# A change to a kernel

A Trainium2 kernel in raw Bass. Each change is traced through the code before it is run; then its result is given, and at the end why.

## The inputs

The reference program's inputs, by name, type and shape:

~~~text
x: float32 [32, 128, 128]
ctx_1024: float32 [32, 77, 128]
mask_Bx1xSxS2_ff1: float32 [32, 1, 128, 77]
L0_attn_Wq: float32 [128, 128]
L0_attn_Wk: float32 [128, 128]
L0_attn_Wv: float32 [128, 128]
L0_attn_Wo: float32 [128, 128]
L0_attn_gn_weight: float32 [128]
L0_attn_gn_bias: float32 [128]
L0_xattn_wq_w: float32 [128, 128]
L0_xattn_wq_b: float32 [128]
L0_xattn_wk_w: float32 [128, 128]
L0_xattn_wk_b: float32 [128]
L0_xattn_wv_w: float32 [128, 128]
L0_xattn_wv_b: float32 [128]
L0_xattn_wo_w: float32 [128, 128]
L0_xattn_wo_b: float32 [128]
L0_ffn_ln1_g: float32 [128]
L0_ffn_ln1_b: float32 [128]
L0_ffn_attn_w: float32 [128, 128]
L0_ffn_ln2_g: float32 [128]
L0_ffn_ln2_b: float32 [128]
L0_ffn_gate_w: float32 [8, 128]
L0_ffn_gate_proj: float32 [8, 512, 128]
L0_ffn_up_proj: float32 [8, 512, 128]
L0_ffn_down_proj: float32 [8, 128, 512]
L1_attn_W_write: float32 [128, 128]
L1_attn_W_read: float32 [128, 128]
L1_attn_decay: float32 []
L1_attn_log_alpha: float32 []
L1_xattn_Wq: float32 [128, 128]
L1_xattn_Wk: float32 [128, 128]
L1_xattn_Wv: float32 [128, 128]
L1_xattn_Wp: float32 [128, 128]
L1_xattn_bp: float32 [128]
L1_xattn_lq1: float32 [4]
L1_xattn_lk1: float32 [4]
L1_xattn_lq2: float32 [4]
L1_xattn_lk2: float32 [4]
L1_xattn_subln_w: float32 [8]
L1_ffn_Wg: float32 [8, 128]
L1_ffn_W1: float32 [8, 256, 128]
L1_ffn_W2: float32 [8, 128, 256]
L1_ffn_W3: float32 [8, 256, 128]
~~~

## The kernel

This version passes the check below. Parts that the changes do not touch are left out, as marked.

~~~python
import math
from contextlib import ExitStack
import concourse.bass as bass
import numpy as np
from concourse import mybir
F32 = mybir.dt.float32
ALU = mybir.AluOpType
ACT = mybir.ActivationFunctionType
AX = mybir.AxisListType
RMAX = bass.bass_isa.ReduceOp.max
P = 128
STOP = 6
class Engines:
# ... lines 14 to 16 left out
        self.queue = {e: [] for e in self.ORDER}
        self.progress, self.count, self.last = {}, {}, {}
    def sem(self, name):
        return self.ctx.enter_context(self.nc.semaphore(name))
    def stage(self, name):
        for e in self.ORDER[1:]:
            self.progress[e] = self.sem(f"{name}_{e}_done")
            self.count[e] = 0
    def do(self, engine, what, *waits, tell=True):
        step = [[w for w in waits if w is not None], what, None, 1]
        self.queue[engine].append(step)
        if not tell:
            return None
        self.count[engine] += 1
        step[2] = self.progress[engine]
        token = (self.progress[engine], self.count[engine])
        self.last[engine] = token
        return token
    def dma(self, engine, name, out, in_, *waits, **how):
        s = self.sem(f"{name}_landed")
        self.queue[engine].append([[w for w in waits if w is not None],
                                   lambda e: e.dma_start(out, in_, **how), s, 16])
        return (s, 16)
    def wait(self, engine, *waits):
        self.queue[engine].append([[w for w in waits if w is not None], None, None, 0])
    def join(self):
        ends = dict(self.last)
        for e in self.ORDER:
            self.wait(e, *[t for f, t in ends.items() if f != e])
    def emit(self, block):
        def body(name):
            def run(eng):
                seen = {}
                for waits, what, s, by in self.queue[name]:
# ... lines 51 to 63 left out
def build(nc, D, out):
    NB, S, C = D["x_tok"].shape[1], D["x_T"].shape[2], D["x_T"].shape[0]
    SK = D["ctx_T"].shape[2]
    GB = 4
    NG = NB // GB
    GN = GB * S
    EPS = 1e-5
    NE0, I0 = D["gate_T"].shape[1], D["gate_T"].shape[2]
    NE1, I1 = D["w1_T"].shape[1], D["w1_T"].shape[2]
    CAP = NB * S // NE1
    NEG = 1e9
    with ExitStack() as ctx:
        def sb(name, shape, dt=F32, scope=ctx):
            return scope.enter_context(nc.sbuf_tensor(name, shape, dt))
        E = Engines(nc, ctx)
        do = E.do
        ps = ctx.enter_context(nc.psum_tensor("ps", [P, 8, 512], F32))
        x_tok = sb("x_tok_sb", [P, NB, C])
        x_Tp = sb("x_T_sb", [P, NB * S + 8])
        x_T = x_Tp[:, 8:].rearrange("p (b t) -> p b t", b=NB)
# ... lines 84 to 88 left out
        rows = sb("rows_sb", [P, 3, P])
        gates = sb("gates_sb", [P, 2, 8])
        lams = sb("lams_sb", [P, 4, D["lams"].shape[2]])
        n_mats = D["mats"].shape[1]
        mats = sb("mats_sb", [P, n_mats, P])
        picks = sb("picks_sb", [P, D["picks"].shape[1]])
# ... lines 95 to 97 left out
        rstd = sb("rstd", [P, NB])
        minus_half = sb("minus_half", [P, P])
        EW = max(2 * NE0 * I0 + NE0 * I0, 2 * NE1 * I1 + NE1 * I1)
        expert_w = sb("expert_w", [P, EW])
        PJ = {n: i for i, n in enumerate(PROJ)}
# ... lines 103 to 109 stand in the diff
                for h in range(2)]
# ... lines 111 to 116 stand in the diff
        l_decay = E.dma("sync", "decay", decay_T[:, :, :], D["decay"])
# ... lines 118 to 123 stand in the diff
        gate_T = expert_w[:, 0:n0].rearrange("p (e i) -> p e i", e=NE0)
        up_T = expert_w[:, n0:2 * n0].rearrange("p (e i) -> p e i", e=NE0)
        down_T = expert_w[:, 2 * n0:3 * n0].rearrange("p (e k c) -> p e k c", e=NE0, c=C)
        l_moe0 = [E.dma("sync", "gate_T", gate_T, D["gate_T"]), E.dma("sync", "up_T", up_T, D["up_T"]),
# ... lines 128 to 133 stand in the diff
        def group(G):
            return slice(G * GB, (G + 1) * GB)
        def layer_stats(G, ready):
            t = ready
            for b in range(G * GB, (G + 1) * GB):
                t = do("vector", lambda e, b=b: e.bn_stats(stats[:, b, :], x_tok[:, b, :]), ready)
            for b in range(G * GB, (G + 1) * GB):
                t2 = do("vector", lambda e, b=b: e.bn_aggr(mv[:, b, :], stats[:, b, :]), t)
            g = group(G)
            t3 = do("gpsimd", lambda e: e.tensor_scalar(veps[:, g], mv[:, g, 1], EPS, None, ALU.add), t2)
            return do("gpsimd", lambda e: e.tensor_tensor(rstd[:, g], veps[:, g], minus_half[:, 0:GB], ALU.pow),
                      t3, t_half)
        def residual(G, summand, ready, times=1.0):
# ... lines 147 to 150 left out
        def normalize(G, ready, dst=None, *waits):
            dst = x_tok if dst is None else dst
            for i, b in enumerate(range(G * GB, (G + 1) * GB)):
                o = dst[:, b, :] if dst is x_tok else dst[:, i, :]
                t = do("vector", lambda e, b=b, o=o: e.tensor_scalar(
                    o, x_tok[:, b, :], mv[:, b, 0:1], rstd[:, b:b + 1], ALU.subtract, ALU.mult), ready, *waits)
            return t
        def turn(src, bank, *waits):
            for i in range(GB):
                t = do("tensor", lambda e, i=i, tile=src(i): e.transpose(ps[:, bank, i * S:(i + 1) * S], tile, ident),
                       *waits, l_mats, tell=i == GB - 1)
            return t
        def bank4(bank):
            return ps[:, bank, :].rearrange("p (b c) -> p b c", b=GB)
        def renew_xT(G, ready, bank, bank_free):
            t = turn(lambda i: x_tok[:, G * GB + i, :], bank, ready, bank_free)
            return do("scalar", lambda e: e.copy(x_T[:, group(G), :], bank4(bank)), t)
        def output():
# ... lines 169 to 174 stand in the diff
        NH, HD = 8, C // 8
        kT = sb("ret_kT", [P, 2, GN], scope=a_scope)
        qB = sb("ret_qB", [P, 2, 2, GN], scope=a_scope)
        vB = sb("ret_v", [P, 2, GB, 4, 2, 32], scope=a_scope)
        t_zero = do("gpsimd", lambda e: e.memset(vB[:, :, :, :, :, :], 0.0))
        aT = sb("ret_aT", [P, 3, 2, 2, S], scope=a_scope)
        yT = sb("ret_yT", [P, NB, S], scope=a_scope)
# ... lines 182 to 190 left out
        def ret_project(G, which):
# ... lines 192 to 204 left out
            else:
                for i in range(GB):
                    t = do("tensor", lambda e, i=i: e.matmul(ps[:, 7, i * S:(i + 1) * S], x_T[:, G * GB + i, :],
                                                             W("ret_v"), start=True, stop=True),
                           free7, tell=i == GB - 1)
                for i in range(GB):
                    flat = vB[:, s, i, :, :, :].rearrange("p g j c -> p g (j c)")
                    dst = bass.AP(tensor=flat.tensor, offset=flat.offset,
                                  ap=[list(flat.ap[0]), [64, 4], [48, 2], [1, HD]])
                    src = ps[:, 7, i * C:(i + 1) * C].rearrange("p (g j d) -> p g j d", g=4, d=HD)
# ... lines 215 to 231 left out
        def ret_values(u):
            b, h = divmod(u, 2)
            G, i = divmod(b, GB)
            bank = 4 + G % 2
# ... lines 236 to 247 left out
        def ret_turn(G):
            for b in range(G * GB, (G + 1) * GB):
                t3 = do("vector", lambda e, b=b: e.bn_stats(ystat[:, b, :], yT[:, b, :]), y_copied[G])
# ... lines 251 to 267 left out
        t3 = do("tensor", lambda e: e.matmul(ps[:, 6, 0:NB], headavg, ymv[:, :, 0], start=True, stop=True), t2)
# ... lines 269 to 280 left out
        for G in range(NG + 2):
# ... lines 282 to 298 left out
        def cross_attention(name, differential):
            scope = ExitStack()
            E.stage(name)
            NA = 2 if differential else 1
            NK = 4 * NA
            UH = 8
            VD = 8
            ND, NPB = 4, 6
# ... lines 307 to 339 left out
            def before(tokens, i):
                return tokens[i] if i >= 0 else None
            def project(G, which):
# ... lines 343 to 370 left out
                else:
# ... lines 372 to 376 left out
                    for i in range(GB):
# ... lines 378 to 383 left out
                        else:
                            bias = rows[0:SK, 0, :].rearrange("p (g j d) -> p g j d", g=4, d=VD)
                            free7 = do("vector", lambda e, dst=dst, src=src, bias=bias: e.tensor_tensor(
# ... lines 387 to 431 left out
            def normalizers(w):
# ... lines 433 to 435 left out
                for att in range(NA):
                    u = w * NA + att
                    l = sums[:, G % 2, att, i, 8 * half:8 * half + 8]
                    ts = do("vector", lambda e, u=u, l=l: e.tensor_reduce(l, pS[:, u % NPB, :, :], AX.X, ALU.add),
                            exp_done[u], before(c_done, G - 2))
                c0, c1 = coef[:, w % 2, :], coef[:, 2 + w % 2, :]
# ... lines 442 to 466 left out
            def values(w):
                nonlocal free6
                b, half = divmod(w, 2)
# ... lines 470 to 506 left out
            def context_out(G):
                nonlocal free7
                s = G % 2
                src = cN if differential else cT
                for i in range(GB):
                    t = do("tensor", lambda e, i=i: e.matmul(
                        ps[:, 7, i * C:(i + 1) * C], src[:, s, i * S:(i + 1) * S], W(name + "_o"),
                        start=True, stop=True), c_done[G], free7, tell=i == GB - 1)
                cT_used[s] = cN_used[s] = t
                b = rows[:, (2 if differential else 1):(3 if differential else 2), :].broadcast_to([P, GB, C])
                g = group(G)
                t2 = do("gpsimd", lambda e: e.tensor_tensor(x_tok[:, g, :], x_tok[:, g, :], b, ALU.add),
                        x_done[G], l_rows)
                E.wait("vector", t2)
                free7, pend[G] = residual(G, bank4(7), t)
            def finish(G):
# ... lines 523 to 528 stand in the diff
                neg_lam = sb(name + "_neg_lam", [P, 1], scope=scope)
                sub_w = sb(name + "_sub_w", [P, 1], scope=scope)
                for a in range(2):
                    ta = do("vector", lambda e, a=a: e.tensor_tensor(
                        lw[:, 4 * a:4 * a + 4], lams[:, 2 * a, :], lams[:, 2 * a + 1, :], ALU.mult), l_lams)
                for a in range(2):
                    tb = do("vector", lambda e, a=a: e.tensor_reduce(
                        lw[:, 8 + a:9 + a], lw[:, 4 * a:4 * a + 4], AX.X, ALU.add), ta)
                tc = do("scalar", lambda e: e.activation(lw[:, 10:12], lw[:, 8:10], ACT.Exp), tb)
# ... lines 538 to 550 left out
            for w in range(NW + per + LV):
# ... lines 552 to 564 left out
                if differential and G >= 1 and j == 4 and G - 1 < NG:
                    rms(G - 1)
                if G >= 1 and j == 6 and G - 1 < NG:
                    context_out(G - 1)
                if (G >= 1 and j == 7) and G - 1 < NG:
# ... lines 570 to 615 stand in the diff
            NT = 2 * NB + NE0
            NX = 4
            rows_d = nc.dram_tensor("moe_rows", (NB * S, C), F32, kind="Internal").ap()
            y_d = nc.dram_tensor("moe_y", (2 * NB * S, C), F32, kind="Internal").ap()
            hB = sb("moe_hB", [P, 3, GB, C], scope=scope)
            n1 = sb("moe_n", [P, 2, GB, C], scope=scope)
            n2 = sb("moe_n2", [P, 3, GB, C], scope=scope)
            nT = sb("moe_nT", [P, 2, GB, S], scope=scope)
            tT = sb("moe_tT", [P, 2, GN], scope=scope)
            lg = sb("moe_logits", [P, NB, NE0], scope=scope)
            free = [None] * 8
            xh_done, row_store = [None] * NG, [None] * NG
            l1_done, l2_done, n1_used, nT_used = [None] * NG, [None] * NG, [None] * 2, [None] * 2
            h_done, tT_used, n2_used = [None] * NG, [None] * 2, [None] * 3
            def stats_of(src, G, ready, *waits):
                for i in range(GB):
                    t = do("vector", lambda e, i=i, tile=src(i): e.bn_stats(stats[:, G * GB + i, :], tile), ready, *waits)
                for i in range(GB):
                    t2 = do("vector", lambda e, i=i: e.bn_aggr(mv[:, G * GB + i, :], stats[:, G * GB + i, :]), t)
                g = group(G)
                t3 = do("gpsimd", lambda e: e.tensor_scalar(veps[:, g], mv[:, g, 1], EPS, None, ALU.add), t2)
                return do("gpsimd", lambda e: e.tensor_tensor(rstd[:, g], veps[:, g], minus_half[:, 0:GB],
                                                              ALU.pow), t3, t_half)
            def normal(dst, src, G, ready, *waits):
                for i in range(GB):
                    b = G * GB + i
                    t = do("vector", lambda e, b=b, to=dst(i), tile=src(i): e.tensor_scalar(
                        to, tile, mv[:, b, 0:1], rstd[:, b:b + 1], ALU.subtract, ALU.mult), ready, *waits)
# ... lines 644 to 682 left out
            weight = sb("rt_weight", [P, 2, NB], scope=scope)
# ... lines 684 to 686 left out
            r_scope = ExitStack()
            wk = sb("rt_work", [P, 8, NB, NE0], scope=r_scope)
# ... lines 689 to 691 left out
            hi = sb("rt_hi", [P, 2, NB], scope=r_scope)
            lo = sb("rt_lo", [P, 2, NB], scope=r_scope)
# ... lines 694 to 697 left out
            hotL = sb("rt_hotL", [P, 8, P], mybir.dt.float16, scope=r_scope)
# ... lines 699 to 820 left out
            def before(tokens, i):
                return tokens[i] if i >= 0 else None
            gather_sem = [E.sem(f"gathered{i}") for i in range(NX)]
            scatter_sem = [E.sem(f"scattered{i}") for i in range(NX)]
            def gather(j):
                i = j % NX
                E.queue["gpsimd"].append([
                    [w for w in (t_src, before(xg_used, j - NX), *(row_store if j == 0 else ())) if w],
                    lambda e: e.indirect_dma_start(
                        out=xg[:, i, :], out_offset=None, in_=rows_d,
                        in_offset=bass.IndirectOffsetOnAxis(ap=src_i[:, j:j + 1], axis=0)),
                    gather_sem[i], 16])
                got[j] = (gather_sem[i], 16 * (j // NX + 1))
# ... lines 834 to 863 left out
            def tile_down(j):
# ... lines 865 to 873 left out
                E.queue["gpsimd"].append([[t2, t_dst], lambda e: e.indirect_dma_start(
                    out=y_d, out_offset=bass.IndirectOffsetOnAxis(ap=dst_i[:, j:j + 1], axis=0),
                    in_=yS[:, i, :], in_offset=None, bounds_check=2 * NB * S - 1, oob_is_err=False),
                    scatter_sem[i], 16])
                stored[j] = (scatter_sem[i], 16 * (j // NX + 1))
            for l in l_moe0:
                E.wait("tensor", l)
# ... lines 881 to 897 left out
            E.wait("sync", *stored[-NX:])
            y2 = sb("moe_y2", [P, 3, 2, GB, C], scope=scope)
            fin = [None] * NG
# ... lines 901 to 919 left out
        def memory():
# ... lines 921 to 923 left out
            w1 = expert_w[:, 0:n1].rearrange("p (e i) -> p e i", e=NE1)
            w3 = expert_w[:, n1:2 * n1].rearrange("p (e i) -> p e i", e=NE1)
            w2 = expert_w[:, 2 * n1:3 * n1].rearrange("p (e k c) -> p e k c", e=NE1, c=C)
            l_moe1 = [E.dma("sync", "w1_T", w1, D["w1_T"]), E.dma("sync", "w3_T", w3, D["w3_T"]),
                      E.dma("sync", "w2_T", w2, D["w2_T"])]
            wc = sb("mem_wc", [P, P], scope=scope)
            sm = sb("mem_scalars", [P, 6], scope=scope)
# ... lines 931 to 944 left out
            free = [None] * 8
            s_used, pend = [None] * 2, [None] * NG
            s_ready, v_ready = [None] * NG, [None] * NG
            for G in range(NG + 2):
                if G < NG:
# ... lines 950 to 955 left out
                    for i in range(GB):
                        c0 = 8 + (G * GB + i) * S
# ... lines 958 to 963 left out
                if G >= 1 and G - 1 < NG:
                    g = G - 1
                    s = g % 2
                    for i in range(GB):
                        t = do("tensor", lambda e, i=i, s=s: e.matmul(
                            ps[:, 4 + s, i * C:(i + 1) * C], sM[:, s, i, :], vC[:, s, i, :], start=True, stop=True),
                            s_ready[g], v_ready[g], free[4 + s], tell=i == GB - 1)
                    s_used[s] = t
                    free[4 + s], pend[g] = residual(g, bank4(4 + s), t, 2.0)
                if G >= 2:
                    g = G - 2
                    x_done[g] = normalize(g, pend[g])
            for g in range(NG):
                xT_done[g] = free[6 + g % 2] = renew_xT(g, x_done[g], 6 + g % 2, free[6 + g % 2])
            E.join()
            scope.close()
            return w1, w3, w2, l_moe1
# ... lines 981 to 1071 stand in the diff
            scope.close()
        if STOP >= 2:
            cross_attention("x0", False)
        if STOP >= 3:
            moe_top2()
        if STOP >= 4:
            got = memory()
        if STOP >= 5:
            cross_attention("x1", True)
        if STOP >= 6:
            expert_choice(*got)
        output()
        E.wait("sync", *stores)
# ... lines 1085 to 1088 left out
COLS = ["gn_w", "gn_b", "xq_b", "xk_b", "ln1_g", "ln1_b", "ln2_g", "ln2_b", "subln_w", "decay", "log_alpha"]
def constants(S, C):
    f = np.float32
    gam = (f(1.0) - np.exp(np.linspace(math.log(1 / 32), math.log(1 / 512), 8, dtype=f))).astype(np.float64)
    s, t = np.arange(S)[:, None], np.arange(S)[None, :]
    decay = np.stack([np.where(t >= s, g ** np.maximum(t - s, 0), 0.0) for g in gam], 1).astype(f)
# ... lines 1095 to 1105 stand in the diff
    import concourse.bacc as bacc
    from concourse.bass_utils import run_bass_kernel_spmd
    i = {k: np.asarray(v) for k, v in inputs.items()}
    B, S, C = i["x"].shape
# ... lines 1110 to 1115 stand in the diff
            i["L1_xattn_Wq"][order].T, i["L1_xattn_Wk"][order].T, i["L1_xattn_Wv"].T, i["L1_xattn_Wp"].T]
    rep = lambda v: np.broadcast_to(np.asarray(v).reshape(1, -1), (P, np.asarray(v).size))
    cols = [i["L0_attn_gn_weight"], i["L0_attn_gn_bias"], i["L0_xattn_wq_b"], i["L0_xattn_wk_b"],
            i["L0_ffn_ln1_g"], i["L0_ffn_ln1_b"], i["L0_ffn_ln2_g"], i["L0_ffn_ln2_b"],
            np.tile(i["L1_xattn_subln_w"], 16), rep(i["L1_attn_decay"])[:, 0], rep(i["L1_attn_log_alpha"])[:, 0]]
    chunked = lambda w: w.reshape(w.shape[0], C, -1, P).transpose(3, 0, 2, 1)
    data = {
        "x_tok": i["x"].transpose(1, 0, 2), "x_T": i["x"].transpose(2, 0, 1),
        "ctx_T": i["ctx_1024"].transpose(2, 0, 1), "mask": i["mask_Bx1xSxS2_ff1"][:, 0].transpose(1, 0, 2),
        "proj": np.stack(proj, 1), "cols": np.stack(cols, 1),
        "rows": np.stack([rep(i["L0_xattn_wv_b"]), rep(i["L0_xattn_wo_b"]), rep(i["L1_xattn_bp"])], 1),
        "gates": np.stack([i["L0_ffn_gate_w"].T, i["L1_ffn_Wg"].T], 1),
        "lams": np.stack([rep(i["L1_xattn_" + n]) for n in ("lq1", "lk1", "lq2", "lk2")], 1),
        "gate_T": i["L0_ffn_gate_proj"].transpose(2, 0, 1), "up_T": i["L0_ffn_up_proj"].transpose(2, 0, 1),
# ... lines 1130 to 1136 stand in the diff
    for name, a in data.items():
        a = np.ascontiguousarray(a)
        arrays[name] = a
        D[name] = nc.dram_tensor(name, a.shape, mybir.dt.from_np(a.dtype), kind="ExternalInput").ap()
    out = nc.dram_tensor("out", (S, B, C), F32, kind="ExternalOutput").ap()
    build(nc, D, out)
    r = run_bass_kernel_spmd(nc, [arrays], core_ids=[0])
    return np.ascontiguousarray(r.results[0]["out"].transpose(1, 0, 2))
~~~

## The check

Each version is built for the chip and then run in the instruction-level simulator with its race detector on. The run must end, and the outputs must be finite and agree with the reference within bounds. A version can fail by a data race, a semaphore race, a deadlock, NaN or inf, wrong values, a read of memory that it has not written, or a refusal by the build. The simulator fills memory that was never written with NaN and refuses most reads of bytes that still belong to an earlier tile. The race detector takes semaphore waits and drains, with what follows from them, as order. Queue order serves between TensorE's matmuls and transposes, except in the row-tile case below; on another engine it does not order a compute instruction's write after an earlier compute instruction's read, whatever the distance. It also counts as data races, when nothing orders them, two engines on one PSUM bank and 32-partition quadrant, reads included; two matmuls from different row tiles of one tiling mode into one bank and quadrant; and two Pool instructions in which different Q7 cores both read or both write the same 16 partitions, the cores being counted from each operand's start partition. A wait on an engine's compute instruction covers its earlier compute instructions. Most reads of SBUF or PSUM bytes last written under another tensor's name are refused, padding included.

## Change 1, to the kernel above

~~~diff
--- before.py
+++ after.py
@@ -103,7 +103,7 @@
         CO = {n: i for i, n in enumerate(COLS)}
         W = lambda n: proj[:, PJ[n], :]
         col = lambda n: cols[:, CO[n]:CO[n] + 1]
-        ident, headavg, diffs, causal, below, ones, mean8 = [mats[:, i, :] for i in range(7)]
+        ident, headavg, diffs, causal, below, ones, mean8, same, before16 = [mats[:, i, :] for i in range(9)]
         E.stage("start")
         l_proj = E.dma("sync", "proj", proj[:, :, :], D["proj"])
         l_xT = [E.dma("sync", f"x_T{h}", x_T[:, h * 16:h * 16 + 16, :], D["x_T"][:, h * 16:h * 16 + 16, :])
@@ -111,6 +111,7 @@
         l_picks = E.dma("sync", "picks", picks[:, :], D["picks"])
         l_cols = E.dma("sync", "cols", cols[:, :], D["cols"])
         l_mats = E.dma("sync", "mats", mats[:, :, :], D["mats"])
+        gate_pad = sb("gate_pad_sb", [P, D["gate_pad"].shape[1]])
         iota16 = sb("iota16", [P, P], mybir.dt.float16)
         a_scope = ExitStack()
         decay_T = sb("decay_T", [P, 8, S], scope=a_scope)
@@ -118,6 +119,7 @@
         l_xtok = E.dma("sync", "x_tok", x_tok[:, :, :], D["x_tok"])
         l_ctx = E.dma("sync", "ctx_T", ctx_T[:, :, :], D["ctx_T"])
         l_rows = E.dma("sync", "rows", rows[:, :, :], D["rows"])
+        l_gate_pad = E.dma("sync", "gate_pad", gate_pad[:, :], D["gate_pad"])
         l_gates = E.dma("sync", "gates", gates[:, :, :], D["gates"])
         l_lams = E.dma("sync", "lams", lams[:, :, :], D["lams"])
         n0 = NE0 * I0
@@ -128,6 +130,8 @@
                   E.dma("sync", "down_T", down_T, D["down_T"])]
         iotas = picks[:, 14:14 + P]
         tokens = picks[:, 14 + P:14 + P + NB // 2]
+        expert_of = picks[:, 30 + P:38 + P]
+        powers = picks[:, 38 + P:38 + P + 27]
         t_i16 = do("gpsimd", lambda e: e.tensor_copy(iota16[:, :], iotas), l_picks)
         t_half = do("gpsimd", lambda e: e.memset(minus_half[:, :], -0.5))
         t_pad = do("gpsimd", lambda e: e.memset(x_Tp[:, 0:8], 0.0))
@@ -169,6 +173,9 @@
             for G in range(NG):
                 stores.append(E.dma("sync", f"out{G}", out[:, group(G), :], x_tok[:, group(G), :], x_done[G]))
         stores = []
+        rows_d = nc.dram_tensor("choice_rows", (NB * S, C), F32, kind="Internal").ap()
+        sums_d = nc.dram_tensor("choice_sums", (NB * S, C), F32, kind="Internal").ap()
+        row_store, sum_store = [], []
         x_done = [l_xtok] * NG
         xT_done = [l_xT[G * GB // 16] for G in range(NG)]
         E.stage("retention")
@@ -523,6 +530,10 @@
                 nonlocal free7
                 x_done[G] = normalize(G, pend[G])
                 free7 = xT_done[G] = renew_xT(G, x_done[G], 7, free7)
+                if differential:
+                    for what, to, done in (("rows", rows_d, row_store), ("sums", sums_d, sum_store)):
+                        done.append(E.dma("sync", f"x1_{what}{G}", to[G * GN:(G + 1) * GN, :].rearrange(
+                            "(b t) c -> t b c", b=GB), x_tok[:, group(G), :], x_done[G]))
             if differential:
                 lam_init = 0.8 - 0.6 * math.exp(-0.3 * 4)
                 lw = sb(name + "_lw", [P, 12], scope=scope)
@@ -570,46 +581,6 @@
                     finish(G - 1)
             E.join()
             scope.close()
-        def experts(name, G, src_T, ready, gate, up, down, NE, NI, weight, hS, sG, acc, acc_ready, w_ready, st):
-            NC = NI // P
-            for ex in range(NE):
-                for c in range(NC):
-                    k = st["k"]
-                    st["k"] += 1
-                    bg, bu = (k % 3) * 2, (k % 3) * 2 + 1
-                    tg = do("tensor", lambda e, c=c, ex=ex, bg=bg: e.matmul(
-                        ps[:, bg, :], gate[:, ex, c * P:(c + 1) * P], src_T, start=True, stop=True),
-                        ready, st["free"][bg])
-                    tu = do("tensor", lambda e, c=c, ex=ex, bu=bu: e.matmul(
-                        ps[:, bu, :], up[:, ex, c * P:(c + 1) * P], src_T, start=True, stop=True),
-                        st["free"][bu])
-                    sl = k % 3
-                    st["free"][bg] = ts = do("scalar", lambda e, bg=bg, sl=sl: e.activation(
-                        sG[:, sl, :], ps[:, bg, :], ACT.Silu), tg, st["sg"][sl])
-                    hp = (ex % 2) * NC + c
-                    st["free"][bu] = st["sg"][sl] = th = do("vector", lambda e, bu=bu, sl=sl, hp=hp:
-                        e.tensor_tensor(hS[:, hp, :], sG[:, sl, :], ps[:, bu, :], ALU.mult),
-                        ts, tu, st["h"][ex % 2])
-                if st["todo"]:
-                    st["todo"].pop()()
-                def down_product(ex=ex, th=th):
-                    bank = 6 + st["y"] % 2
-                    st["y"] += 1
-                    for i in range(GB):
-                        for c in range(NC):
-                            t = do("tensor", lambda e, i=i, c=c: e.matmul(
-                                ps[:, bank, i * C:(i + 1) * C], hS[:, (ex % 2) * NC + c, i * S:(i + 1) * S],
-                                down[:, ex, c, :], start=c == 0, stop=c == NC - 1),
-                                th, st["free"][bank], tell=(i == GB - 1 and c == NC - 1))
-                    st["h"][ex % 2] = t
-                    for i in range(GB):
-                        t2 = do("vector", lambda e, i=i: e.scalar_tensor_tensor(
-                            acc[:, i, :], ps[:, bank, i * C:(i + 1) * C], weight(G * GB + i, ex), acc[:, i, :],
-                            ALU.mult, ALU.add), t, acc_ready, w_ready, st["acc"])
-                    st["acc"] = st["free"][bank] = t2
-                st["todo"].append(down_product)
-        def new_state():
-            return {"k": 0, "y": 0, "free": [None] * 8, "sg": [None] * 3, "h": [None] * 2, "todo": [], "acc": None}
         def moe_top2():
             scope = ExitStack()
             E.stage("moe")
@@ -981,91 +952,257 @@
         def expert_choice(w1, w3, w2, l_moe1):
             scope = ExitStack()
             E.stage("choice")
-            NS = NB * NE1
+            JR = P // NE1
+            TW = NB * S // JR
+            BJ = TW // S
             K = 26
-            scS = sb("ch_scores", [P, NE1, NB], scope=scope)
-            wk = sb("ch_work", [P, 6, NE1, NB], scope=scope)
-            sm = sb("ch_small", [P, 16, NE1], scope=scope)
-            half = sb("ch_halves", [P, K + 1], scope=scope)
-            wgt = sb("ch_weights", [P, NE1, NB], scope=scope)
-            hS = sb("ch_h", [P, 4, GN], scope=scope)
-            sG = sb("ch_s", [P, 3, GN], scope=scope)
-            for b in range(NB):
-                t = do("tensor", lambda e, b=b: e.matmul(ps[:, 0, b * 8:b * 8 + 8], x_T[:, b, :], gates[:, 1, :],
-                                                         start=True, stop=True), tell=b == NB - 1)
+            TILES = CAP // P
+            LO, HI = 32, CAP // 32
+            FAR = 3.0e38
+            F16 = mybir.dt.float16
             v = lambda f, *w: do("vector", f, *w)
-            p = lambda f, *w: do("gpsimd", f, *w)
-            a = v(lambda e: e.tensor_copy(scS[:, :, :].rearrange("p e b -> p b e"),
-                                          ps[:, 0, 0:NS].rearrange("p (b e) -> p b e", b=NB)), t)
-            S_ = scS[:, :, :]
-            r_ = lambda i: sm[:, i, :]
-            bc = lambda x: x.unsqueeze(2).broadcast_to([P, NE1, NB])
-            a1 = v(lambda e: e.tensor_reduce(r_(0), S_, AX.X, ALU.max), a)
-            a2 = v(lambda e: e.tensor_reduce(r_(1), S_, AX.X, ALU.max, apply_absolute_value=True), a)
-            m1 = p(lambda e: e.partition_all_reduce(r_(2), r_(0), P, RMAX), a1)
-            m2 = p(lambda e: e.partition_all_reduce(r_(3), r_(1), P, RMAX), a2)
-            lo, hi, mid, mx, big = r_(4), r_(5), r_(6), r_(2), r_(3)
-            a3 = v(lambda e: e.tensor_reduce(sm[:, 7, 0:1], big, AX.X, ALU.max), m2)
-            a4 = v(lambda e: e.tensor_scalar(lo, big, 0.0, sm[:, 7, 0:1], ALU.mult, ALU.subtract), a3)
-            a5 = v(lambda e: e.tensor_scalar(hi, lo, -1.001, 1e-30, ALU.mult, ALU.add), a4)
-            a6 = v(lambda e: e.tensor_scalar(half[:, 0:1], sm[:, 7, 0:1], 1.0, None, ALU.mult), a5)
+            pe = lambda f, *w: do("tensor", f, *w)
+            r_scope = ExitStack()
+            idx_i = sb("ch_token", [P, NE1 * TILES], mybir.dt.int32, scope=scope)
+            edge = sb("ch_edge", [P, NE1 + 2], scope=scope)
+            rsum = sb("ch_rsum", [P, NE1], scope=scope)
+            sA = sb("ch_scores", [P, TW], scope=r_scope)
+            fl = sb("ch_flags", [P, 6, TW], scope=r_scope)
+            eS = sb("ch_exp", [P, TW], scope=r_scope)
+            one = sb("ch_ones", [P, TW], scope=r_scope)
+            junk = sb("ch_junk", [P, TW], F16, scope=r_scope)
+            same16 = sb("ch_same", [P, P], F16, scope=r_scope)
+            cnt = sb("ch_count", [P, 1], F16, scope=r_scope)
+            mids = sb("ch_mids", [P, K + 1], scope=r_scope)
+            half = sb("ch_halves", [P, K + 1], scope=r_scope)
+            nhalf = sb("ch_minus_halves", [P, K + 1], scope=r_scope)
+            step = sb("ch_step", [P, 2], scope=r_scope)
+            rm = sb("ch_row_max", [P, 2], scope=r_scope)
+            row = sb("ch_rows", [1, P + NE1 + 2], scope=r_scope)
+            side = sb("ch_side", [P, 2, K], scope=r_scope)
+            sm = sb("ch_small", [P, 12], scope=r_scope)
+            per_e = sb("ch_per_expert", [P, NE1], scope=r_scope)
+            rk_i = sb("ch_rank_i", [P, 2, NB, NE1], mybir.dt.int32, scope=r_scope)
+            rk = sb("ch_rank", [P, 2, NB * NE1], F16, scope=r_scope)
+            tok16 = sb("ch_tok16", [P, NB // 2], F16, scope=r_scope)
+            hotL = sb("ch_hotL", [P, NB * NE1, LO], F16, scope=r_scope)
+            hotH = sb("ch_hotH", [P, NB * NE1, HI], F16, scope=r_scope)
+            inv = sb("ch_inv", [P, 4, 2, HI], scope=r_scope)
+            for j in range(JR):
+                t = pe(lambda e, j=j: e.matmul(ps[:, 0, 0:TW], gate_pad[:, JR - 1 - j:JR - 1 - j + P],
+                                               x_T[:, BJ * j:BJ * (j + 1), :], start=j == 0, stop=j == JR - 1),
+                       l_gate_pad)
+            t_one = do("gpsimd", lambda e: e.memset(one[:, :], 1.0))
+            t_same = do("gpsimd", lambda e: e.tensor_copy(same16[:, :], same))
+            t_tok = do("gpsimd", lambda e: e.tensor_copy(tok16[:, :], tokens))
+            a = v(lambda e: e.tensor_copy(sA[:, :], ps[:, 0, 0:TW]), t)
+            a = v(lambda e: e.tensor_reduce(rm[:, 0:1], sA[:, :], AX.X, ALU.max), a)
+            a = v(lambda e: e.tensor_reduce(rm[:, 1:2], sA[:, :], AX.X, ALU.max, apply_absolute_value=True), a)
+            for i in range(2):
+                t = pe(lambda e, i=i: e.transpose(ps[0:1, 1, i * P:(i + 1) * P], rm[:, i:i + 1], ident), a)
+            a = v(lambda e: e.tensor_reduce(row[:, P + NE1 + 1:P + NE1 + 2],
+                                            ps[0:1, 1, 0:P].rearrange("p (e j) -> p e j", e=NE1)[:, 0, :],
+                                            AX.X, ALU.max), t)
+            a = v(lambda e: e.tensor_reduce(row[:, P:P + NE1], ps[0:1, 1, 0:P].rearrange("p (e j) -> p e j", e=NE1),
+                                            AX.X, ALU.max), a)
+            a = v(lambda e: e.tensor_scalar(row[:, P:P + NE1], row[:, P:P + NE1], -1.0, None, ALU.mult), a)
+            a = v(lambda e: e.tensor_reduce(row[:, P + NE1:P + NE1 + 1], ps[0:1, 1, P:2 * P], AX.X, ALU.max), a)
+            a = v(lambda e: e.tensor_copy(row[:, 0:P].rearrange("p (e j) -> p e j", e=NE1),
+                                          row[:, P:P + NE1].unsqueeze(2).broadcast_to([1, NE1, JR])), a)
+            t = pe(lambda e: e.matmul(ps[:, 2, 0:NE1 + 1], ones[0:1, :], row[0:1, P:P + NE1 + 1],
+                                      start=True, stop=True), a)
+            t = pe(lambda e: e.matmul(ps[:, 2, NE1 + 1:NE1 + 2], row[0:1, 0:P], ones[0:1, 0:1],
+                                      start=True, stop=True), a)
+            a = t_edge = v(lambda e: e.tensor_copy(edge[:, :], ps[:, 2, 0:NE1 + 2]), t)
+            big = edge[:, NE1:NE1 + 1]
+            t_exp = do("scalar", lambda e: e.activation(eS[:, :], sA[:, :], ACT.Exp, bias=edge[:, NE1 + 1:NE1 + 2]), a)
+            v(lambda e: e.memset(mids[:, 0:1], 0.0))
+            v(lambda e: e.tensor_scalar(half[:, :], powers, big, None, ALU.mult), a)
+            a = v(lambda e: e.tensor_scalar(nhalf[:, :], powers, big, -1.0, ALU.mult, ALU.mult), a)
             for k in range(K):
-                a6 = v(lambda e, k=k: e.tensor_scalar(half[:, k + 1:k + 2], half[:, k:k + 1], 0.5, None, ALU.mult), a6)
-            cur = v(lambda e: e.tensor_scalar(mid, lo, half[:, 0:1], None, ALU.add), a6)
-            hdone = None
-            for k in range(K):
-                g = v(lambda e: e.tensor_tensor(wk[:, 0, :, :], S_, bc(mid), ALU.is_ge), cur)
-                g = v(lambda e: e.tensor_reduce(r_(8), wk[:, 0, :, :], AX.X, ALU.add), g)
-                g = do("tensor", lambda e: e.matmul(ps[:, 1, 0:NE1], ones, r_(8), start=True, stop=True), g)
-                g1 = v(lambda e: e.tensor_scalar(r_(9), ps[:, 1, 0:NE1], float(CAP), 1e30, ALU.is_ge, ALU.mult), g, hdone)
-                g2 = v(lambda e, k=k: e.tensor_scalar(r_(10), ps[:, 1, 0:NE1], float(CAP), half[:, k:k + 1],
-                                                      ALU.is_ge, ALU.mult), g)
-                h1 = v(lambda e: e.tensor_tensor(r_(11), mid, r_(9), ALU.add), g1)
-                g3 = v(lambda e: e.tensor_tensor(lo, lo, r_(10), ALU.add), g2)
-                h2 = v(lambda e: e.tensor_tensor(hi, hi, r_(11), ALU.min), h1)
-                cur = v(lambda e, k=k: e.tensor_scalar(mid, lo, half[:, k + 1:k + 2], None, ALU.add), g3, h1)
-            a = h2
-            sure, tied = wk[:, 1, :, :], wk[:, 2, :, :]
-            a = v(lambda e: e.tensor_tensor(sure, S_, bc(hi), ALU.is_ge), a, cur)
-            a = v(lambda e: e.tensor_tensor(tied, S_, bc(lo), ALU.is_ge), a)
-            a = v(lambda e: e.tensor_tensor(tied, tied, sure, ALU.subtract), a)
-            a = v(lambda e: e.tensor_reduce(r_(8), sure, AX.X, ALU.add), a)
-            t1 = do("tensor", lambda e: e.matmul(ps[:, 2, 0:NE1], ones, r_(8), start=True, stop=True), a)
-            t2 = do("tensor", lambda e: e.matmul(ps[:, 3, 0:NS], below, tied, start=True, stop=True), a)
-            t3 = do("tensor", lambda e: e.matmul(ps[:, 4, 0:NS], ones, tied, start=True, stop=True), a)
-            a = v(lambda e: e.tensor_scalar(r_(12), ps[:, 2, 0:NE1], -1.0, float(CAP), ALU.mult, ALU.add), t1)
-            v3 = lambda ap: ap.rearrange("p (e b) -> p e b", e=NE1)
-            z = v(lambda e: e.memset(wk[:, 3:5, :, :], 0.0), a)
-            a = v(lambda e: e.tensor_copy(wk[:, 3, :, 1:NB], v3(ps[:, 4, 0:NS])[:, :, 0:NB - 1]), t3, z)
-            src, dst, sh = 3, 4, 1
-            while sh < NB:
-                a = v(lambda e, s=src, d=dst, sh=sh: e.tensor_tensor(
-                    wk[:, d, :, sh:NB], wk[:, s, :, sh:NB], wk[:, s, :, 0:NB - sh], ALU.add), a)
-                a = v(lambda e, s=src, d=dst, sh=sh: e.tensor_copy(wk[:, d, :, 0:sh], wk[:, s, :, 0:sh]), a)
-                src, dst, sh = dst, src, sh * 2
-            a = v(lambda e, s=src: e.tensor_tensor(wk[:, 5, :, :], wk[:, s, :, :], v3(ps[:, 3, 0:NS]), ALU.add), a, t2)
-            a = v(lambda e: e.tensor_tensor(wk[:, 0, :, :], wk[:, 5, :, :], bc(r_(12)), ALU.is_lt), a)
-            a = v(lambda e: e.tensor_tensor(wk[:, 5, :, :], wk[:, 0, :, :], tied, ALU.mult), a)
-            a = v(lambda e: e.tensor_tensor(wk[:, 1, :, :], wk[:, 5, :, :], sure, ALU.add), a)
-            c = v(lambda e: e.tensor_tensor(wk[:, 0, :, :], S_, bc(mx), ALU.subtract), a, m1)
-            c = do("scalar", lambda e: e.activation(wk[:, 2, :, :], wk[:, 0, :, :], ACT.Exp), c)
-            c = v(lambda e: e.tensor_tensor(wk[:, 5, :, :], wk[:, 2, :, :], wk[:, 1, :, :], ALU.mult), c)
-            c = v(lambda e: e.tensor_reduce(r_(8), wk[:, 5, :, :], AX.X, ALU.add), c)
-            c = do("tensor", lambda e: e.matmul(ps[:, 5, 0:NE1], ones, r_(8), start=True, stop=True), c)
-            c = v(lambda e: e.reciprocal(r_(9), ps[:, 5, 0:NE1]), c)
-            c = v(lambda e: e.tensor_tensor(wgt[:, :, :], wk[:, 5, :, :], bc(r_(9)), ALU.mult), c)
+                g = v(lambda e, k=k: e.tensor_scalar(junk[:, :], sA[:, :], mids[:, k:k + 1], 0.0, ALU.is_ge, ALU.add,
+                                                     accum_out=cnt[:, :]), a)
+                g = pe(lambda e, k=k: e.matmul(ps[:, 3, k:k + 1], same16[:, :], cnt[:, :], start=True, stop=True),
+                       g, t_same)
+                g = v(lambda e, k=k: e.tensor_scalar(step[:, 0:1], ps[:, 3, k:k + 1], float(CAP), half[:, k:k + 1],
+                                                     ALU.is_ge, ALU.mult), g)
+                a = v(lambda e, k=k: e.scalar_tensor_tensor(mids[:, k + 1:k + 2], step[:, 0:1], mids[:, k:k + 1],
+                                                            nhalf[:, k + 1:k + 2], ALU.add, ALU.add), g)
+            lo, hi = sm[:, 0:1], sm[:, 1:2]
+            g = v(lambda e: e.tensor_scalar(side[:, 0, :], ps[:, 3, 0:K], float(CAP), -FAR, ALU.is_lt, ALU.mult), a)
+            g1 = v(lambda e: e.tensor_scalar(side[:, 1, :], ps[:, 3, 0:K], float(CAP), FAR, ALU.is_ge, ALU.mult), a)
+            g = v(lambda e: e.tensor_tensor(side[:, 0, :], side[:, 0, :], mids[:, 0:K], ALU.add), g)
+            g1 = v(lambda e: e.tensor_tensor(side[:, 1, :], side[:, 1, :], mids[:, 0:K], ALU.add), g1)
+            g = v(lambda e: e.tensor_reduce(lo, side[:, 0, :], AX.X, ALU.max), g)
+            a = v(lambda e: e.tensor_reduce(hi, side[:, 1, :], AX.X, ALU.min), g1)
+            sure, tied, upto, sel, rank = [fl[:, i, :] for i in range(5)]
+            a = v(lambda e: e.tensor_scalar(sure, sA[:, :], hi, 0.0, ALU.is_ge, ALU.add, accum_out=sm[:, 2:3]), a)
+            a = v(lambda e: e.scalar_tensor_tensor(tied, sA[:, :], lo, sure, ALU.is_ge, ALU.subtract), a, g)
+            a = v(lambda e: e.tensor_tensor_scan(upto, one[:, :], tied, 0.0, ALU.mult, ALU.add), a, t_one)
+            t = pe(lambda e: e.matmul(ps[:, 4, 0:1], same, sm[:, 2:3], start=True, stop=False), a)
+            t = pe(lambda e: e.matmul(ps[:, 4, 0:1], before16, upto[:, TW - 1:TW], start=False, stop=True), a)
+            a = v(lambda e: e.tensor_scalar(sm[:, 3:4], ps[:, 4, 0:1], -1.0, float(CAP), ALU.mult, ALU.add), t)
+            a = v(lambda e: e.scalar_tensor_tensor(upto, upto, sm[:, 3:4], tied, ALU.is_le, ALU.mult), a)
+            a = t_sel = v(lambda e: e.tensor_tensor(sel, upto, sure, ALU.add), a)
+            a = v(lambda e: e.tensor_tensor_scan(rank, one[:, :], sel, 0.0, ALU.mult, ALU.add), a)
+            t = pe(lambda e: e.matmul(ps[:, 4, 1:2], before16, rank[:, TW - 1:TW], start=True, stop=True), a)
+            a = v(lambda e: e.tensor_copy(sm[:, 4:5], ps[:, 4, 1:2]), t)
+            a = v(lambda e: e.scalar_tensor_tensor(rank, rank, sm[:, 4:5], sel, ALU.add, ALU.mult), a)
+            for h in range(BJ):
+                t = pe(lambda e, h=h: e.transpose(ps[:, 5, h * P:(h + 1) * P], rank[:, h * S:(h + 1) * S], ident), a)
+            rank_T = ps[:, 5, 0:BJ * P].rearrange("p (h e j) -> p j h e", h=BJ, j=JR)
+            r0, r1 = rk_i[:, 0, :, :], rk_i[:, 1, :, :]
+            fl0, fl1 = [rk_i[:, i, :, :].rearrange("p b e -> p (b e)") for i in range(2)]
+            for h in range(BJ):
+                a = v(lambda e, h=h: e.tensor_scalar(
+                    r0.rearrange("p (j h) e -> p j h e", h=BJ)[:, :, h, :], rank_T[:, :, h, :], -1.0, None, ALU.add), t)
+            g = v(lambda e: e.tensor_single_scalar(fl1, fl0, 5, ALU.arith_shift_right), a)
+            g1 = v(lambda e: e.tensor_single_scalar(fl0, fl0, LO - 1, ALU.bitwise_and), g)
+            g = v(lambda e: e.tensor_copy(rk[:, 1, :], fl1), g)
+            g1 = v(lambda e: e.tensor_copy(rk[:, 0, :], fl0), g1)
+            HB = NB // 2
+            EH = 4
+            for hf in range(2):
+                w = slice(hf * HB * NE1, (hf + 1) * HB * NE1)
+                n = HB * NE1
+                gh = v(lambda e, w=w: e.tensor_tensor(
+                    hotH[:, w, :], iota16[:, 0:HI].unsqueeze(1).broadcast_to([P, n, HI]),
+                    rk[:, 1, w].unsqueeze(2).broadcast_to([P, n, HI]), ALU.is_equal), g)
+                gl = v(lambda e, w=w: e.tensor_tensor(
+                    hotL[:, w, :], iota16[:, 0:LO].unsqueeze(1).broadcast_to([P, n, LO]),
+                    rk[:, 0, w].unsqueeze(2).broadcast_to([P, n, LO]), ALU.is_equal), g1)
+                hv = hotH[:, w, :].rearrange("p (b e) i -> p b (e i)", b=HB)
+                gh = do("gpsimd", lambda e, hv=hv: e.tensor_tensor(
+                    hv, hv, tok16[:, :].unsqueeze(2).broadcast_to([P, HB, NE1 * HI]), ALU.mult), gh, t_tok)
+                for q in range(NE1 // EH):
+                    c0 = (q * 2 + hf) * EH * HI
+                    for b in range(HB):
+                        r = (hf * HB + b) * NE1 + q * EH
+                        t = pe(lambda e, b=b, c0=c0, r=r: e.matmul(
+                            ps[:, 6, c0:c0 + EH * HI], hotL[:, r:r + EH, :].rearrange("p e i -> p (e i)"),
+                            hotH[:, r:r + EH, :].rearrange("p e i -> p (e i)"), start=b == 0, stop=b == HB - 1),
+                            gh, gl)
+            part = ps[:, 6, 0:4 * EH * HI].rearrange("p (q f e i) -> p f q e i", q=2, f=2, e=EH)
+            for x in range(EH):
+                a = v(lambda e, x=x: e.tensor_copy(inv[32 * x:32 * x + 32, 0:2, :, :],
+                                                   part[32 * x:32 * x + 32, :, :, x, :]), t)
+            A, B_, C_, D_ = [inv[:, i, :, :].rearrange("p q i -> p (q i)") for i in range(4)]
+            a = v(lambda e: e.tensor_scalar(C_, B_, 0.0, float(HB * S), ALU.is_gt, ALU.mult), a)
+            a = v(lambda e: e.tensor_tensor(A, A, B_, ALU.add), a)
+            a = v(lambda e: e.scalar_tensor_tensor(D_, C_, -1.0, A, ALU.add, ALU.add), a)
+            where = inv[:, 3, :, :].rearrange("p q (t u) -> p q u t", u=P // LO)
+            for x in range(EH):
+                for u in range(P // LO):
+                    dst = ps[LO * u:LO * u + LO, 7, 0:NE1 * TILES].rearrange("p (q x t) -> p q x t", q=2, x=EH)
+                    t = pe(lambda e, x=x, u=u, dst=dst: e.matmul(
+                        dst[:, :, x, :], ident[:, LO * x:LO * x + LO], where[:, :, u, :], start=True, stop=True), a)
+            t_idx = a = v(lambda e: e.tensor_copy(idx_i[:, :], ps[:, 7, 0:NE1 * TILES]), t)
+            a = v(lambda e: e.scalar_tensor_tensor(fl[:, 5, :], eS[:, :], 1.0, sel, ALU.mult, ALU.mult,
+                                                   accum_out=sm[:, 5:6]), a, t_exp)
+            a = v(lambda e: e.tensor_scalar(per_e[:, :], expert_of, sm[:, 5:6], None, ALU.mult), a)
+            t = pe(lambda e: e.matmul(ps[:, 4, 8:8 + NE1], ones, per_e[:, :], start=True, stop=True), a)
+            t_rsum = v(lambda e: e.reciprocal(rsum[:, :], ps[:, 4, 8:8 + NE1]), t)
             E.join()
-            st = new_state()
+            r_scope.close()
+            NC = I1 // P
+            NXG, NY = 4, 2
+            xg = sb("ch_x", [P, NXG, TILES, C], scope=scope)
+            xgT = sb("ch_xT", [P, NE1, CAP], scope=scope)
+            gS = sb("ch_g", [P, 2, NC, CAP], scope=scope)
+            hS = sb("ch_h", [P, 2, NC, CAP], scope=scope)
+            yS = sb("ch_y", [P, NY, TILES, C], scope=scope)
+            wS = sb("ch_w", [P, NE1, TILES], scope=scope)
+            bfree = [None] * 8
+            got, xT_ready, xT_read, h_ready, h_used, g_used = [[None] * NE1 for _ in range(6)]
+            logit = [None] * NE1
+            gather_sem = [E.sem(f"choice_gathered{i}") for i in range(TILES)]
+            scatter_sem = [E.sem(f"choice_scattered{i}") for i in range(TILES)]
+            def before(tokens, i):
+                return tokens[i] if i >= 0 else None
+            def gather(x):
+                for i in range(TILES):
+                    n = x * TILES + i
+                    E.queue["gpsimd"].append([
+                        [w for w in (t_idx, before(xT_read, x - NXG), *(row_store if x == 0 else ())) if w],
+                        lambda e, n=n, i=i: e.indirect_dma_start(
+                            out=xg[:, x % NXG, i, :], out_offset=None, in_=rows_d,
+                            in_offset=bass.IndirectOffsetOnAxis(ap=idx_i[:, n:n + 1], axis=0)),
+                        gather_sem[i], 16])
+                got[x] = [(s, 16 * (x + 1)) for s in gather_sem]
+            def turn_x(x):
+                for i in range(TILES):
+                    t = pe(lambda e, i=i: e.transpose(ps[:, 4, i * P:(i + 1) * P], xg[:, x % NXG, i, :], ident),
+                           got[x][i], bfree[4])
+                xT_read[x] = t
+                bfree[4] = xT_ready[x] = do("scalar", lambda e: e.copy(xgT[:, x, :], ps[:, 4, :]), t)
+            def slot_scores(x):
+                for i in range(TILES):
+                    n = (x * TILES + i) * NE1
+                    t = pe(lambda e, i=i, n=n: e.matmul(ps[:, 5, n:n + NE1], xgT[:, x, i * P:(i + 1) * P],
+                                                        gates[:, 1, :], start=True, stop=True), xT_ready[x])
+                logit[x] = t
+            def slot_weights():
+                for x in range(NE1):
+                    src = ps[:, 5, x * TILES * NE1:(x + 1) * TILES * NE1].rearrange("p (i e) -> p i e", e=NE1)
+                    t = do("scalar", lambda e, x=x, src=src: e.activation(
+                        wS[:, x, :], src[:, :, x], ACT.Exp, bias=edge[:, x:x + 1]), logit[NE1 - 1])
+                return t
+            def gate_up(x):
+                for c in range(NC):
+                    bg, bu = 2 * c, 2 * c + 1
+                    tg = pe(lambda e, c=c, bg=bg: e.matmul(ps[:, bg, :], w1[:, x, c * P:(c + 1) * P], xgT[:, x, :],
+                                                           start=True, stop=True), xT_ready[x], bfree[bg])
+                    tu = pe(lambda e, c=c, bu=bu: e.matmul(ps[:, bu, :], w3[:, x, c * P:(c + 1) * P], xgT[:, x, :],
+                                                           start=True, stop=True), bfree[bu])
+                    bfree[bg] = ts = do("scalar", lambda e, c=c, bg=bg: e.activation(
+                        gS[:, x % 2, c, :], ps[:, bg, :], ACT.Silu), tg, before(h_ready, x - 2))
+                    bfree[bu] = th = v(lambda e, c=c, bu=bu: e.tensor_tensor(
+                        hS[:, x % 2, c, :], gS[:, x % 2, c, :], ps[:, bu, :], ALU.mult),
+                        ts, tu, before(h_used, x - 2))
+                h_ready[x] = th
+            def down(x):
+                bank = 6 + x % 2
+                for i in range(TILES):
+                    for c in range(NC):
+                        t = pe(lambda e, i=i, c=c: e.matmul(
+                            ps[:, bank, i * C:(i + 1) * C], hS[:, x % 2, c, i * P:(i + 1) * P], w2[:, x, c, :],
+                            start=c == 0, stop=c == NC - 1), h_ready[x], bfree[bank])
+                h_used[x] = t
+                for i in range(TILES):
+                    t2 = v(lambda e, i=i: e.tensor_scalar(
+                        yS[:, x % NY, i, :], ps[:, bank, i * C:(i + 1) * C], wS[:, x, i:i + 1], rsum[:, x:x + 1],
+                        ALU.mult, ALU.mult), t, t_weights, *([(s, 16 * (x - NY + 1)) for s in scatter_sem]
+                                                             if x >= NY else ()))
+                    n = x * TILES + i
+                    E.queue["gpsimd"].append([
+                        [t2, *([(s, 16 * x) for s in scatter_sem] if x else sum_store)],
+                        lambda e, n=n, i=i: e.indirect_dma_start(
+                            out=sums_d, out_offset=bass.IndirectOffsetOnAxis(ap=idx_i[:, n:n + 1], axis=0),
+                            in_=yS[:, x % NY, i, :], in_offset=None, compute_op=ALU.add),
+                        scatter_sem[i], 16])
+                bfree[bank] = t2
+            for l in l_moe1:
+                E.wait("tensor", l)
+            for x in range(NXG):
+                gather(x)
+            for x in range(NE1):
+                turn_x(x)
+                if x + NXG < NE1:
+                    gather(x + NXG)
+                slot_scores(x)
+            t_weights = slot_weights()
+            for x in range(NE1 + 1):
+                if x < NE1:
+                    gate_up(x)
+                if x >= 1:
+                    down(x - 1)
             fin = [None] * NG
+            done = [(s, 16 * NE1) for s in scatter_sem]
             for G in range(NG + 1):
                 if G < NG:
-                    st["acc"] = x_done[G]
-                    for l in l_moe1:
-                        E.wait("tensor", l)
-                    experts("choice", G, x_T[:, group(G), :], None, w1, w3, w2, NE1, I1,
-                            lambda b, ex: wgt[:, ex, b:b + 1], hS, sG, x_tok[:, group(G), :], x_done[G], c, st)
-                    st["todo"].pop()()
-                    fin[G] = layer_stats(G, st["acc"])
+                    l = E.dma("sync", f"sum{G}", x_tok[:, group(G), :],
+                              sums_d[G * GN:(G + 1) * GN, :].rearrange("(b t) c -> t b c", b=GB), *done)
+                    fin[G] = layer_stats(G, l)
                 if G >= 1:
                     g = G - 1
                     x_done[g] = normalize(g, fin[g])
@@ -1095,11 +1232,13 @@
     p = np.arange(P)
     headavg = (p[:, None] // 16 == p[None, :] // 16) / 16.0
     mats = np.stack([np.eye(P), headavg, np.maximum(t - 1 - s, 0), (t > s) & (s > 0), s < t, np.ones((P, P)),
-                     (p[:, None] // 8 == p[None, :] // 8) / 8.0],
+                     (p[:, None] // 8 == p[None, :] // 8) / 8.0, p[:, None] // 16 == p[None, :] // 16,
+                     (p[:, None] // 16 == p[None, :] // 16) & (p[:, None] < p[None, :])],
                     1).astype(f)
     picks = np.concatenate([(p[:, None] % 32) // 16 == np.arange(2), (p[:, None] % 32) // 8 == np.arange(4),
                             (p[:, None] % 32) // 4 == np.arange(8), np.broadcast_to(p, (P, P)),
-                            p[:, None] + 1 + P * np.arange(16)],
+                            p[:, None] + 1 + P * np.arange(16), p[:, None] // 16 == np.arange(8),
+                            np.broadcast_to(0.5 ** np.arange(27), (P, 27))],
                            1).astype(f)
     return decay, mats, picks
 def kernel(**inputs):
@@ -1110,6 +1249,8 @@
     order = np.array([(a * 16 + 4 * g + j) * 4 + d for g in range(4) for a in range(2) for j in range(4)
                       for d in range(4)])
     decay, mats, picks = constants(S, C)
+    gate_pad = np.zeros((C, 15 + P), i["L1_ffn_Wg"].dtype)
+    gate_pad[:, 15::16] = i["L1_ffn_Wg"].T
     proj = [i["L0_attn_Wq"].T, i["L0_attn_Wk"].T, i["L0_attn_Wv"].T, i["L0_attn_Wo"].T,
             i["L0_xattn_wq_w"], i["L0_xattn_wk_w"], i["L0_xattn_wv_w"], i["L0_xattn_wo_w"],
             i["L0_ffn_attn_w"].T, i["L1_attn_W_write"], i["L1_attn_W_read"].T,
@@ -1130,7 +1271,7 @@
         "down_T": chunked(i["L0_ffn_down_proj"]),
         "w1_T": i["L1_ffn_W1"].transpose(2, 0, 1), "w3_T": i["L1_ffn_W3"].transpose(2, 0, 1),
         "w2_T": chunked(i["L1_ffn_W2"]),
-        "decay": decay, "mats": mats, "picks": picks,
+        "gate_pad": gate_pad, "decay": decay, "mats": mats, "picks": picks,
     }
     nc = bacc.Bacc("TRN2", target_bir_lowering=False, num_devices=1)
     arrays, D = {}, {}
~~~

### Trace

1. The hunks, in order.
 - Names: `same` and `before16` become mats 7 and 8.
 - Loads: a `gate_pad` tile and its DMA; `expert_of` and `powers` cut from `picks`.
 - DRAM: `choice_rows` and `choice_sums`, with `row_store` and `sum_store`.
 - `finish`: two stores of `x_tok` per group when `differential`.
 - `experts` and `new_state` are removed.
 - `expert_choice` is rewritten: routing in banks 0-7, then gather, expert products in banks 0-7, accumulating scatter, reload. New semaphores for its gathers and scatters are `choice_gathered{i}` and `choice_scattered{i}`.
 - Host: `mats`, `picks` and `gate_pad` grow.

2. Sizes. The two `x_T` halves of 16 blocks give NB = 32. With S = C = 128 and NE1 = 8: CAP = 512, TILES = 4, JR = 16, TW = 256, BJ = 2, LO = 32, HI = 16. Banks `2 * c + 1` beside bank 4 fit NC = 2. The largest new tiles are `hotL` (256·32·2 = 16 KiB), `hotH` (8 KiB) and, after `r_scope.close()`, `xgT` (16 KiB). The total cannot be formed from the printed lines.

3. Host columns. `picks` is 2+4+8 = 14, then P, then 16, so `expert_of` starts at 30+P and `powers` at 38+P; both match. `gate_pad[:, 15::16]` in 143 columns takes 15, 31, ..., 127, eight columns. The slice starting at 15-j puts expert e at output row 16e+j, paired with blocks 2j and 2j+1. The 16 matmuls accumulate over bank 0 with `start=j==0`. Correct.

4. Row maxima. `rm` is transposed to one partition in bank 1. `row[:, P + NE1 + 1]` is written and never read. The K=1 matmuls put -max per expert, `big`, and the partition's own -max in `edge`, ten columns, all written before `edge` reads them. Both use the same row tile. Closed by `ps[:, 2, NE1 + 1:NE1 + 2]`.

5. Bisection. mid 0 is 0. With `step` = half[k] or 0, mid 1 is +big/2 or -big/2. The last trip, k = 25, reads column 26 of 27. `cnt` is fp16, but it holds at most 256, exact. Is an fp16 accumulator output refused by the builder? No printed line permits or refuses it, so this stays unknown. Bank 3: the matmul of trip k+1 waits on the vector count, which waits on `a` of trip k, so PE and Vector alternate. `start=True` clears bits, not data, as the Trainium skill's page "PSUM — Partial Sum Buffer" states, so columns 0..25 survive for `ps[:, 3, 0:K]`.

6. Ranks. `before16` as lhsT gives the exclusive sum inside an expert's 16 rows; the scan gives the inclusive sum inside a row. Unselected entries become -1: the shift by 5 gives -1, which matches no `iota16` column. Selected ones are 0..511, so high parts are 0..15. `rank_T` (h e j) maps to block 2j+h, matching step 3.

7. Inversion. For r = b·8 + 4q the matmul gives 128 rows (e, lo) by 64 columns (e, hi); the copy keeps the diagonal e = x. Column offsets are (2q+hf)·64, which `part` undoes. Tokens are at most 2048 in fp16, exact; `C_` adds 2048 for the second half. The groups in bank 6 close one after another, so no group's `start` falls inside another open group. Are hot tiles overwritten while Pool multiplies? Slices `w` of the two halves are disjoint; PE waits on `gh, gl`. Bank 7 outputs go to partitions 32u with disjoint columns 16q+4x+t, and slot 128t+32u+lo is right. All 32 columns of all four quadrants are written before `idx_i` copies them.

8. Scope change. `E.join()` precedes `r_scope.close()`; `idx_i`, `edge` and `rsum` belong to the outer scope and stay. `xg`, `xgT`, `gS`, `hS`, `yS` and `wS` are each fully written before their reads. Old bytes are not read.

9. Gathers. The wait list is `t_idx`, `before(xT_read, x - NXG)` and, for x = 0, `row_store`. The increment is `gather_sem[i], 16` and the expected count is `got[x] = [(s, 16 * (x + 1)) for s in gather_sem]`.
 - `for x in range(NXG): gather(x)` issues x = 0..3 with no wait on any landing.
 - Semaphore i = 0 is therefore incremented by the gathers n = 0, 4, 8 and 12, all possibly in flight together.
 - `turn_x(0)`, i = 0, waits for 16 on it.

10. Can that 16 be met otherwise? The page "DMA: Bandwidth & Descriptors" says that on the Pool path 16 engines each post +1 and finish independently, and that two DMAs in flight on one semaphore let the wait pass before the earlier one has landed; it asks for one semaphore per in-flight slot. Eight posts from n = 0 and eight from n = 4 satisfy `turn_x(0)` while half of `xg[:, 0, 0, :]` is old. Does Pool queue order help? The same page says that DMAs through one engine or queue are not ordered in completion. No wait in `gather` stands between n = 0 and n = 4.

11. A middle trip: gather(4) waits on `xT_read[0]`, which rests on the count 16 only, while 32, 48 and 64 may still be pending. The last, x = 7, waits for 128, which is the whole sum and safe. By contrast the `moe_top2` gather uses `i = j % NX` with a wait on `xg_used` j-NX, so each semaphore has one DMA in flight. Here the semaphores are numbered by tile and the slots by expert; the counts do not separate slots. The suspicion stands.

12. Scatters. Semaphore i is again per tile, but each scatter of expert x waits on `(s, 16 * x)` for all four, so expert x-1 has landed before x is issued. The four of one expert name distinct rows, since ranks map to unique tokens. `yS` reuse waits on 16·(x-1), and for x = 2 that is 16, met only by expert 0 because expert 1's issue itself waited on 16. Closed by `[(s, 16 * x) for s in scatter_sem]`.

13. Stores and reload. The gathers wait on `row_store` and the first scatters on `sum_store`; the reload of `x_tok` waits on `done` = 128 on each scatter semaphore, which follows both. `moe_top2` binds its own `rows_d`, so no mix-up. Closed.

14. Expert products. gate/up use banks 0-3, transposes 4, scores 5, down 6-7. `bfree` carries the last reader for banks 0-4 and 6-7; bank 5 is written once and read once after `logit[NE1 - 1]`. `gS` waits on `h_ready` x-2 and `hS` on `h_used` x-2. Closed.

15. Weighing. Routing arithmetic holds. The shared gather semaphore is certain to be present on every schedule: four increments of 16 with nothing ordering them, and a wait for 16 among them. The fp16 accumulator could be refused earlier, but no printed line shows that. The forecast is a semaphore race at the first `turn_x` wait on `choice_gathered`.

Verdict before the run: it fails with a semaphore race (chance of passing: 17 in 100).

### Result

The version failed with a semaphore race.

~~~text
SemaphoreRace: PE (I-8929) waits for semaphore $196 choice_gathered0 >= 16, which can be met by Pool (I-16904) (incremented it to 16) and also by Pool (I-16940) (incremented it to 64): on hardware the wait may pass after either.
~~~

## Trying a fix

Steps 9 to 11 found this: $196 `choice_gathered0` >= 16 is PE's wait in `turn_x(0)`; Pool's I-16904 and I-16940 are gathers sharing it. Each slot and tile needs its own semaphore. Separately, `half` reads `edge` through `big` without waiting on `t_edge`; that wait is added.

~~~diff
--- before.py
+++ after.py
@@ -1018,5 +1018,5 @@
             t_exp = do("scalar", lambda e: e.activation(eS[:, :], sA[:, :], ACT.Exp, bias=edge[:, NE1 + 1:NE1 + 2]), a)
             v(lambda e: e.memset(mids[:, 0:1], 0.0))
-            v(lambda e: e.tensor_scalar(half[:, :], powers, big, None, ALU.mult), a)
+            v(lambda e: e.tensor_scalar(half[:, :], powers, big, None, ALU.mult), t_edge)
             a = v(lambda e: e.tensor_scalar(nhalf[:, :], powers, big, -1.0, ALU.mult, ALU.mult), a)
             for k in range(K):
@@ -1116,5 +1116,5 @@
             got, xT_ready, xT_read, h_ready, h_used, g_used = [[None] * NE1 for _ in range(6)]
             logit = [None] * NE1
-            gather_sem = [E.sem(f"choice_gathered{i}") for i in range(TILES)]
+            gather_sem = [[E.sem(f"choice_gathered{r}_{i}") for i in range(TILES)] for r in range(NXG)]
             scatter_sem = [E.sem(f"choice_scattered{i}") for i in range(TILES)]
             def before(tokens, i):
@@ -1128,6 +1128,6 @@
                             out=xg[:, x % NXG, i, :], out_offset=None, in_=rows_d,
                             in_offset=bass.IndirectOffsetOnAxis(ap=idx_i[:, n:n + 1], axis=0)),
-                        gather_sem[i], 16])
-                got[x] = [(s, 16 * (x + 1)) for s in gather_sem]
+                        gather_sem[x % NXG][i], 16])
+                got[x] = [(s, 16 * (x // NXG + 1)) for s in gather_sem[x % NXG]]
             def turn_x(x):
                 for i in range(TILES):
~~~

Each gather semaphore now serves experts x and x+4. The second gather waits on `xT_read[x]`, which follows PE's wait for 16, so waits for 16 and 32 are unambiguous. Twelve semaphores are added; with $196 as the first before, the later ones should stay below 256. Scatter counts are already ordered by their issue waits. A data race or value fault elsewhere in the new routing may still have been hidden, but none is visible. Chance of passing: 77 in 100.

The patched version passed the check.

The run confirms that the gather semaphores no longer race; the patched version was not run on a chip. The patch cures the fault and keeps the prefetch over four slots.

"without waiting on `t_edge`" is false: the failing line already waited on `a`, the same token there, so that edit changes nothing. "Each slot and tile needs its own semaphore" overstates: one per slot with waits for 64 and 128 would do.

## Why change 1 failed

The Trainium skill's page "DMA: Bandwidth & Descriptors" decides the case: with DMAs in flight on one semaphore, a wait can pass before the earlier one has landed. Before the change `expert_choice` had no gathers and read `x_T` directly.

A chip could read stale rows: the page reports stale data on trn2 from this pattern, in one test program. This kernel on a chip: not run.

The trace in hindsight. The forecast before the first run was right, and steps 9 and 10 decided it.

Step 8 is false where it says of `xg` and the others "each fully written before their reads. Old bytes are not read": in the failing version `turn_x(0)` may read `xg[:, 0, 0, :]` before its gather has landed, as step 10 itself shows.

Step 5's doubt about the fp16 accumulator output is settled: the patched version passed the check, and neither the patch nor the run touches that line's form. Step 2's untotalled space is settled likewise. Step 11's contrast with `moe_top2` rests partly on left-out lines that set `xg_used`.

To carry over. When a change prefetches into several buffer slots by DMA, check for each wait that every increment which it does not count is ordered after the wait, or after the increments that it counts. One semaphore per slot is one way, where a slot's next DMAs wait for its reader; issue waits such as those of the scatters, whose semaphores go by tile as well, are another. The gathers of the failing version had neither, so several DMAs could fill one count.
